# A change to a kernel

A Trainium2 kernel in raw Bass. Each change is traced through the code before it is run; then its result is given, and at the end why.

## The inputs

The reference program's inputs, by name, type and shape:

~~~text
L0_attn_hidden_states: float32 [4, 512, 256]
L0_attn_norm1_w: float32 [256]
L0_attn_in_proj_w: float32 [256, 1288]
L0_attn_conv_w: float32 [768, 4]
L0_attn_conv_b: float32 [768]
L0_attn_dt_bias: float32 [8]
L0_attn_A_log: float32 [8]
L0_attn_D_param: float32 [8]
L0_attn_mixer_norm_w: float32 [512]
L0_attn_out_proj_w: float32 [512, 256]
L0_attn_norm2_w: float32 [256]
L0_attn_gate_w: float32 [256, 704]
L0_attn_up_w: float32 [256, 704]
L0_attn_down_w: float32 [704, 256]
L0_ffn_gate_w: float32 [256, 8]
L0_ffn_w1: float32 [8, 256, 896]
L0_ffn_w2: float32 [8, 896, 256]
L0_ffn_w3: float32 [8, 256, 896]
~~~

## The kernel

This version passes the check below. Parts that the changes do not touch are left out, as marked.

~~~python
from contextlib import ExitStack
import numpy as np
import concourse.bass as bass
from concourse import mybir
P = 128
SEQS, SEQ = 4, 512
TOKENS = SEQS * SEQ
CH = SEQ // P
D = 256
KD = D // P
INNER = 512
HEADS, HD = 8, 64
STATE = 128
CONV = INNER + 2 * STATE
CB = CONV // P
TAPS = 4
PROJ = 2 * INNER + 2 * STATE + HEADS
INTER = 704
JB = -(-INTER // P)
REST = INTER - (JB - 1) * P
assert 2 * REST == P
E, TOP = 8, 2
M = 896
MB = M // P
HALF = M // 2
TILES = TOKENS * TOP // P + E - 1
LIST = TOKENS // P
SLOT_TILES = E * LIST + TILES - E - LIST + 1
EXPERT = 2 * KD * M + MB * D
EARLY = 2
assert EARLY % 2 == 0 and E % 2 == 0 and TILES % 2 == 1
LN_EPS, RMS_EPS = 1e-5, 1e-6
SERIES = 8
F32 = mybir.dt.float32
I32 = mybir.dt.int32
ALU = mybir.AluOpType
ACT = mybir.ActivationFunctionType
AX = mybir.AxisListType.X
C_ID, C_UPTO, C_AFTER, C_BEFORE, C_ONES = 0, P, 2 * P, 3 * P, 4 * P
C_RANK = 5 * P
C_LISTS = C_RANK + E
C_FULL = C_LISTS + E
C_TILE = C_FULL + LIST
C_ROW = C_TILE + TILES
C_TOKEN = C_ROW + 1
C_POW = C_TOKEN + SEQS * CH
N_CONST = C_POW + 4
V_N1, V_MN, V_N2 = 0, KD, KD + 4
V_CW = V_N2 + KD
V_CB = V_CW + CB * TAPS
V_DTB = V_CB + CB
V_ALOG = V_DTB + HEADS
V_D = V_ALOG + HEADS
N_VEC = V_D + HEADS
# ... lines 55 to 72 left out
class Steps:
    def __init__(self, eng, sem, length):
        self.eng, self.sem, self.length = eng, sem, length
    def start(self, n):
        self.n, self.k = n, 0
    def then(self, ins):
        self.k += 1
        assert self.k <= self.length
        ins.then_inc(self.sem, 1)
        self.eng.wait_ge(self.sem, self.n * self.length + self.k)
    def end(self):
        assert self.k == self.length, (self.k, self.length)
def nth(n, per, k):
    return n * per + (k + 1)
def build(nc, hidden, vecs, consts, empty, in_proj, out_proj, gate_w, up_w, down_w,
          router_w, w1, w2, w3, out):
    xn_rows = nc.dram_tensor("xn_rows", [TOKENS + P, D], F32).ap()
    lists = nc.dram_tensor("lists", [SLOT_TILES * P, 2], F32).ap()
    ctx = ExitStack()
    with ctx:
        def sem(name):
            return ctx.enter_context(nc.semaphore(name))
        COLS = 53200
        big = ctx.enter_context(nc.sbuf_tensor("big", [P, COLS], F32))
        at = [EARLY * EXPERT]
        def cols(*shape):
            n = int(np.prod(shape))
            a = at[0]
            at[0] += n
            assert at[0] <= COLS, at[0]
            v = big[:, a:a + n]
            if len(shape) == 2:
                v = v.rearrange("p (a b) -> p a b", b=shape[1])
            if len(shape) == 3:
                v = v.rearrange("p (a b c) -> p a b c", b=shape[1], c=shape[2])
            return v
# ... lines 109 to 127 left out
        SOON = at[0] // EXPERT
# ... lines 129 to 140 left out
        dec = cols(3, CH, HEADS)
        dtx, dta, dtu, dtd, dtr, dts, dts2, dtq, dtp, dtl, dtv, dA = (cols(CH, HEADS) for _ in range(12))
        st6 = cols(CH, 6)
        mv = cols(CH, 2)
        ve, rs, rr, t4a, t4b, cur_rs, ssy, ry, vy, ssh, rh, vh, ve2, rs2 = (cols(CH) for _ in range(14))
        cur_mv = cols(CH, 2)
        st6b = cols(CH, 6)
        mv2 = cols(CH, 2)
        late_end = at[0]
        at[0] = E * EXPERT
        moe_small = at[0]
        xg = cols(2, KD * P)
        xT = cols(KD, P)
        sa = cols(2, HALF)
        ha = cols(MB, P)
        hTs = cols(MB, P)
        ys = cols(D)
        at[0] = max(at[0], late_end)
        cst = cols(N_CONST)
        vec = cols(N_VEC)
        wr = cols(KD, E)
        aneg = cols(HEADS)
        zero = cols(D)
        lg, rd, re_, rp, req, rsc, o1, o2, rq, sel, rpos, radr, rt = (cols(CH, E) for _ in range(13))
        rmx, rsum, rrec, rm1, rm2, p1, p2, ps12, pr12 = (cols(CH) for _ in range(9))
        rec = cols(CH, TOP, 2)
        slotf = cols(CH, TOP)
        slot = cols(CH, TOP).bitcast(I32)
        rec_last = cols(CH, TOP, 2)
        slot_last = cols(CH, TOP).bitcast(I32)
        run = cols(E)
# ... lines 172 to 193 left out
        ones = cst[:, C_ONES:C_ONES + P]
        def expert_cols(e, off, n):
            return big[:, bass.ds(e * EXPERT + off, n)]
        ps = ctx.enter_context(nc.psum_tensor("ps", [P, 8 * 512], F32))
        def bank(k, n=1):
            return ps[:, k * 512:(k + n) * 512]
        small_in, win_in, wout_in, wout_scaled, rest_in, x_first, x_rest = map(sem, ("small_in", "win_in", "wout_in", "wout_scaled", "rest_in", "x_first", "x_rest"))
        early_in, expert_in, lists_in, zeroed, pads_out = map(sem, ("early_in", "expert_in", "lists_in", "zeroed", "pads_out"))
        aneg_exp, aneg_ready, run_zero, pad_zero = map(sem, ("aneg_exp", "aneg_ready", "run_zero", "pad_zero"))
        ln1_var, ln1_r, h_ready, hT_ps, hT0_taken, hT1_taken = map(sem, ("ln1_var", "ln1_r", "h_ready", "hT_ps", "hT0_taken", "hT1_taken"))
        cur_kept = sem("cur_kept")
        dt_ps, dt_taken, dt_abs, dt_exp, dA_ready, dec_ps, dec_taken = map(sem, ("dt_ps", "dt_taken", "dt_abs", "dt_exp", "dA_ready", "dec_ps", "dec_taken"))
        xbc_ps, tap_done, conv_taken, xc_ready = map(sem, ("xbc_ps", "tap_done", "conv_taken", "xc_ready"))
        z_ps, z_taken = map(sem, ("z_ps", "z_taken"))
        xs_ps, xs_taken, bg_ps, bg_taken, seg_ps, seg_taken = map(sem, ("xs_ps", "xs_taken", "bg_ps", "bg_taken", "seg_ps", "seg_taken"))
        mda_ready, xdt_ready, xdtd_ready, xsd_ready, em_ready = map(sem, ("mda_ready", "xdt_ready", "xdtd_ready", "xsd_ready", "em_ready"))
        off_ps, off_scaled, y_ps, y_taken, s_ps, s_taken, y3_ready, y4_ready, ssy_ready, ry_ready = map(sem, ("off_ps", "off_scaled", "y_ps", "y_taken", "s_ps", "s_taken", "y3_ready", "y4_ready", "ssy_ready", "ry_ready"))
        yT_ps, yT_taken, o_ps, o_taken, xh_ready, ssh_ready, rh_ready = map(sem, ("yT_ps", "yT_taken", "o_ps", "o_taken", "xh_ready", "ssh_ready", "rh_ready"))
        h2_ready, h2T_ps, h2T0_taken, h2T1_taken = map(sem, ("h2_ready", "h2T_ps", "h2T0_taken", "h2T1_taken"))
        gate_ps, gate_taken, up_ps, up_taken, down_ps, down_taken = map(sem, ("gate_ps", "gate_taken", "up_ps", "up_taken", "down_ps", "down_taken"))
        ln2_var, ln2_r, xn_ready, xn_out, x1_out = map(sem, ("ln2_var", "ln2_r", "xn_ready", "xn_out", "x1_out"))
        xnT_ps, xnT_taken, lg_ps, lg_taken = map(sem, ("xnT_ps", "xnT_taken", "lg_ps", "lg_taken"))
        route_d, route_e, sel_ready, pos_ps, pos_taken, rec_ready, rec_out = map(sem, ("route_d", "route_e", "sel_ready", "pos_ps", "pos_taken", "rec_ready", "rec_out"))
        ridx_ready, erow_ready, recg_in, rec0_in, recT_ps, ids_ready = map(sem, ("ridx_ready", "erow_ready", "recg_in", "rec0_in", "recT_ps", "ids_ready"))
        gidx_ready, sidx_ready, xT_ps, xT_taken = map(sem, ("gidx_ready", "sidx_ready", "xT_ps", "xT_taken"))
        xg_in = tuple(map(sem, ("xg0_in", "xg1_in")))
        a_ps, a_taken, b_ps, b_taken, eT_ps, eT0_taken, eT1_taken, yd_ps, yd_taken, y_added = map(sem, ("a_ps", "a_taken", "b_ps", "b_taken", "eT_ps", "eT0_taken", "eT1_taken", "yd_ps", "yd_taken", "y_added"))
        ln1_step, dt_step, conv_step, gm_step, s_step, a_step, ln2_step, route_step, half_step, table_step = map(sem, ("ln1_step", "dt_step", "conv_step", "gm_step", "s_step", "a_step", "ln2_step", "route_step", "half_step", "table_step"))
        pool_ln1, pool_ry, pool_rh = map(sem, ("pool_ln1", "pool_ry", "pool_rh"))
        ALL = slice(0, CH)
        HALVES = ((SEQS - 1, slice(0, CH // 2)), (SEQS, slice(CH // 2, CH)))
        def over_seqs(eng, body):
            body(0, False, True)
            with eng.Fori(1, SEQS - 1) as b:
                body(b, True, True)
            body(SEQS - 1, True, False)
        block = ctx.enter_context(nc.Block())
        @block.sync
        def _(sp):
            xv = hidden.rearrange("(t p) d -> p t d", p=P)
            sp.dma_start(x[:, 0:CH, :], xv[:, 0:CH, :]).then_inc(x_first, 16)
            sp.dma_start(cst, consts).then_inc(small_in, 16)
            sp.dma_start(vec, vecs).then_inc(small_in, 16)
            sp.dma_start(win, in_proj.rearrange("(k p) n -> p k n", p=P)).then_inc(win_in, 16)
            sp.dma_start(wout, out_proj.rearrange("(k p) n -> p k n", p=P)).then_inc(wout_in, 16)
            sp.dma_start(x[:, CH:, :], xv[:, CH:, :]).then_inc(x_rest, 16)
            for w, full_part, half_part in ((gate_w, wgate, 0), (up_w, wup, REST)):
                w = w.rearrange("(k p) n -> p k n", p=P)
                sp.dma_start(full_part, w[:, :, 0:INTER - REST]).then_inc(rest_in, 16)
                sp.dma_start(wlast[:, :, half_part:half_part + REST], w[:, :, INTER - REST:INTER]).then_inc(rest_in, 16)
            sp.dma_start(wdown[:, 0:JB - 1, :], down_w[0:(JB - 1) * P, :].rearrange("(k p) n -> p k n", p=P)).then_inc(rest_in, 16)
            sp.dma_start(wdown[P - REST:P, JB - 1, :], down_w[(JB - 1) * P:INTER, :]).then_inc(rest_in, 16)
            sp.dma_start(wr, router_w.rearrange("(k p) n -> p k n", p=P)).then_inc(rest_in, 16)
            sp.dma_start(lists, empty).then_inc(lists_in, 16)
            sp.wait_ge(zeroed, 1)
            sp.dma_start(xn_rows[TOKENS:, :], zero).then_inc(pads_out, 16)
            sp.dma_start(out[TOKENS:, :], zero).then_inc(pads_out, 16)
            def load_expert(e, done):
                a = e * EXPERT
                for w, off in ((w1, 0), (w3, KD * M)):
                    sp.dma_start(big[:, a + off:a + off + KD * M].rearrange("p (k n) -> p k n", k=KD),
                                 w[e].rearrange("(k p) n -> p k n", p=P)).then_inc(done, 16)
                sp.dma_start(big[:, a + 2 * KD * M:a + EXPERT].rearrange("p (k n) -> p k n", k=MB),
                             w2[e].rearrange("(k p) n -> p k n", p=P)).then_inc(done, 16)
            def load_next(e):
                if e > EARLY:
                    sp.wait_ge(expert_in, 48 * (e - EARLY))
                load_expert(e, expert_in)
            for e in range(EARLY):
                load_expert(e, early_in)
            x1_rows = out[0:TOKENS, :].rearrange("(t p) d -> p t d", p=P)
            xn_tiles = xn_rows[0:TOKENS, :].rearrange("(t p) d -> p t d", p=P)
            def body(b, prev, nxt):
                sp.wait_ge(down_taken, nth(b, CH, CH - 1))
                sp.dma_start(x1_rows[:, bass.ds(b * CH, CH), :], x[:, bass.ds(b * CH, CH), :]).then_inc(x1_out, 16)
                sp.wait_ge(xn_ready, nth(b, 1, 0) if nxt else SEQS + 1)
                sp.dma_start(xn_tiles[:, bass.ds(b * CH, CH), :], xn).then_inc(xn_out, 16)
            body(0, False, True)
            with sp.Fori(1, SEQS - 1) as b:
                body(b, True, True)
            sp.wait_ge(o_taken, SEQS * CH)
            sp.wait_ge(ssy_ready, SEQS * CH)
            for e in range(EARLY, SOON):
                load_next(e)
            body(SEQS - 1, True, False)
            sp.wait_ge(x1_out, 16 * SEQS)
            sp.wait_ge(xn_out, 16 * SEQS)
            sp.wait_ge(lg_ps, SEQS + 1)
            sp.wait_ge(rec_out, 16 * CH * TOP * SEQS)
            sp.dma_start(rec0, lists[0:P, :]).then_inc(rec0_in, 16)
            for half in range(2):
                sp.wait_ge(xg_in[half], 16)
            for e in range(SOON, E):
                load_next(e)
            sp.wait_ge(pads_out, 32)
            sp.wait_ge(lists_in, 16)
        @block.tensor
        def _(pe):
            mm = nc.tensor.matmul
            def transposed(out_ap, in_ap, n=P):
                return nc.tensor.transpose(out_ap, in_ap, ident[0:n, 0:n])
            def hT_(n):
                pe.wait_ge(h_ready, nth(n, 1, 0))
                for k in range(KD):
                    for t in range(CH):
                        last = transposed(bank(2 + k)[:, t * P:(t + 1) * P], h[:, t, k * P:(k + 1) * P])
                    last.then_inc(hT_ps, 1)
            def dt_(n):
                pe.wait_ge(hT0_taken, nth(n, 1, 0))
                pe.wait_ge(hT1_taken, nth(n, 1, 0))
                for t in range(CH):
                    for k in range(KD):
                        last = mm(bank(1)[:, t * HEADS:(t + 1) * HEADS], hT[:, k, t * P:(t + 1) * P],
                                  win[:, k, PROJ - HEADS:PROJ], start=(k == 0), stop=(k == KD - 1))
                last.then_inc(dt_ps, 1)
            def dec_(n):
                pe.wait_ge(dA_ready, nth(n, 1, 0))
                for i, tri in enumerate((tri_after, tri_upto, ones)):
                    last = mm(bank(1)[:, i * CH * HEADS:(i + 1) * CH * HEADS], tri,
                              dA.rearrange("p a b -> p (a b)"), start=True, stop=True)
                last.then_inc(dec_ps, 1)
            def xbc_(n, j):
                if j >= 2:
                    pe.wait_ge(conv_taken, nth(n, CB, j - 2))
                for k in range(KD):
                    last = mm(bank(4 + j % 2), win[:, k, INNER + j * P:INNER + (j + 1) * P], hT[:, k, :],
                              start=(k == 0), stop=(k == KD - 1))
                last.then_inc(xbc_ps, 1)
            def z_(b, t):
                if t >= 2:
                    pe.wait_ge(z_taken, nth(b, CH, t - 2))
                elif t == 1:
                    pe.wait_ge(dec_taken, nth(b, 1, 0))
                for k in range(KD):
                    last = mm(bank(t % 2), hT[:, k, t * P:(t + 1) * P], win[:, k, 0:INNER],
                              start=(k == 0), stop=(k == KD - 1))
                last.then_inc(z_ps, 1)
            def front(b, c, prev):
# ... lines 332 to 344 left out
                transposed(bank(3)[:, 0:P], xc[:, 4, l])
                mm(bank(3)[:, P:2 * P], xc[:, 4, l], xc[:, 5, l], start=True, stop=True).then_inc(bg_ps, 1)
            def seg_(b, c, prev):
                pe.wait_ge(mda_ready, nth(b, CH, c))
                if c > 0:
                    pe.wait_ge(seg_taken, nth(b, CH, c - 1))
                else:
                    pe.wait_ge(conv_taken, nth(b, CB, CB - 1))
                for i in range(2):
                    last = mm(bank(4 + i), tri_after, mda[:, c % 2, i * 512:(i + 1) * 512], start=True, stop=True)
                last.then_inc(seg_ps, 1)
            def back(b, c, prev):
# ... lines 357 to 360 left out
                else:
                    pe.wait_ge(y_taken, nth(b, CH, c - 1))
                    pe.wait_ge(s_taken, nth(b, CH - 1, c - 1))
                    mm(bank(7), xc[:, 5, l], st, start=True, stop=True).then_inc(off_ps, 1)
                pe.wait_ge(em_ready, nth(b, CH, c))
                pe.wait_ge(xdt_ready, nth(b, CH, c))
# ... lines 367 to 370 left out
                if c < CH - 1:
                    pe.wait_ge(xdtd_ready, nth(b, CH - 1, c))
                    if c == 0 and not prev:
                        pe.wait_ge(z_taken, CH)
                    mm(bank(1), bg[:, c % 2, 0:P], xdtd[:, c % 2, :], start=True, stop=True).then_inc(s_ps, 1)
            def yT_(b, c):
                pe.wait_ge(y4_ready, nth(b, CH, c))
                if c > 0:
                    pe.wait_ge(o_taken, nth(b, CH, c - 1))
                for j in range(4):
                    last = transposed(bank(0)[:, j * P:(j + 1) * P], yb[:, c % 2, j * P:(j + 1) * P])
                last.then_inc(yT_ps, 1)
            def out_(b, c):
                pe.wait_ge(yT_taken, nth(b, CH, c))
                if isinstance(b, int) and b == 0 and c == 0:
                    pe.wait_ge(wout_scaled, 1)
                for k in range(4):
                    last = mm(bank(0)[:, 0:D], yTs[:, k, :], wout[:, k, :], start=(k == 0), stop=(k == 3))
                last.then_inc(o_ps, 1)
            def xnT_(n, t, b):
                if t == 0:
                    pe.wait_ge(xn_ready, nth(n, 1, 0))
                if t < CH - 1:
                    pe.wait_ge(xs_taken, nth(b, CH, t + 1))
                for k in range(KD):
                    last = transposed(bank(2)[:, k * P:(k + 1) * P], xn[:, t, k * P:(k + 1) * P])
                last.then_inc(xnT_ps, 1)
            def logits(n, t, b):
                pe.wait_ge(xnT_taken, nth(n, CH, t))
                pe.wait_ge(bg_taken, nth(b, CH, min(t + 1, CH - 1)))
                for k in range(KD):
                    last = mm(bank(3)[:, D + t * E:D + (t + 1) * E], xnT[:, k, :], wr[:, k, :], start=(k == 0), stop=(k == KD - 1))
                if t == CH - 1:
                    last.then_inc(lg_ps, 1)
            def positions(n, ts=ALL):
                pe.wait_ge(sel_ready, nth(n, 1, 0))
                s = sel[:, ts, :].rearrange("p a b -> p (a b)")
                to = slice(ts.start * E, ts.stop * E)
                mm(bank(6)[:, to], tri_before, s, start=True, stop=True)
                mm(bank(6)[:, CH * E:][:, to], ones, s, start=True, stop=True).then_inc(pos_ps, 1)
            def turn_half(part):
                n, ts = HALVES[part]
                pe.wait_ge(xn_ready, n + 1)
                if part == 1:
                    pe.wait_ge(xnT_taken, (SEQS - 1) * CH + 1)
                for k in range(KD):
                    for t in range(ts.start, ts.stop):
                        last = transposed(bank(2 + k)[:, t * P:(t + 1) * P], xn[:, t, k * P:(k + 1) * P])
                last.then_inc(xnT_ps, 1)
            def half_logits(part):
                n, ts = HALVES[part]
                pe.wait_ge(xnT_taken, (SEQS - 1) * CH + 1 + part)
                for t in range(ts.start, ts.stop):
                    for k in range(KD):
                        last = mm(bank(4 + part)[:, t * E:(t + 1) * E], h2T[:, k, t * P:(t + 1) * P], wr[:, k, :],
                                  start=(k == 0), stop=(k == KD - 1))
                last.then_inc(lg_ps, 1)
# ... lines 428 to 452 left out
            def mlp_down(b, t):
# ... lines 454 to 457 left out
                for j in range(JB):
                    if t == 0 and j == JB - 1:
                        if isinstance(b, int) and b == 0:
                            pe.wait_ge(pad_zero, 2)
                        pe.wait_ge(up_taken, nth(b, JB, j))
                    last = mm(bank(t % 2)[:, 0:D], hid[:, j, t * P:(t + 1) * P], wdown[:, j, :],
                              start=(j == 0), stop=(j == JB - 1))
                last.then_inc(down_ps, 1)
# ... lines 466 to 473 left out
            for t in range(CH):
                xbc_(0, t + 2)
                z_(0, t)
            seg_(0, 0, False)
            front(0, 0, False)
            def body(b, prev, nxt):
                for c in range(CH):
# ... lines 481 to 533 left out
                for j in range(JB):
# ... lines 535 to 537 left out
                    if nxt and j == JB - 2:
                        seg_(b + 1, 0, True)
                if nxt:
                    front(b + 1, 0, True)
                for t in range(CH):
                    mlp_down(b, t)
# ... lines 544 to 560 left out
            pe.wait_ge(ids_ready, 1)
            pe.wait_ge(early_in, 48 * EARLY)
            def xT_(pair, half):
                pe.wait_ge(xg_in[half], 16 * (pair + 1))
                for k in range(KD):
                    last = transposed(bank(6)[:, k * P:(k + 1) * P], xg[:, half, k * P:(k + 1) * P])
                last.then_inc(xT_ps, 1)
            def expert_of(i):
                return pe.value_load(erow[0:1, bass.ds(i, 1)], min_val=0, max_val=E - 1)
            def up(e, off, bk, done):
                for k in range(KD):
                    for n in range(2):
                        last = mm(bank(bk + n)[:, 0:HALF], xT[:, k, :], expert_cols(e, off + k * M + n * HALF, HALF),
                                  start=(k == 0), stop=(k == KD - 1))
                last.then_inc(done, 1)
            def hT_turn(i):
                pe.wait_ge(b_taken, i + 1)
                for j in range(MB):
                    last = transposed(bank(4, 2)[:, j * P:(j + 1) * P], ha[:, j, :])
                last.then_inc(eT_ps, 1)
            def down(i, e, first=False):
                pe.wait_ge(eT0_taken, i + 1)
                pe.wait_ge(eT1_taken, i + 1)
                if not first:
                    pe.wait_ge(yd_taken, i)
                for j in range(MB):
                    last = mm(bank(7)[:, 0:D], hTs[:, j, :], expert_cols(e, 2 * KD * M + j * D, D),
                              start=(j == 0), stop=(j == MB - 1))
                last.then_inc(yd_ps, 1)
            def tile(pair, half, prev, nxt, second=False):
                i = pair * 2 + half
                e = expert_of(i)
                if prev:
                    e_down = expert_of(i - 1)
                pe.wait_ge(xT_taken, i + 1)
                if prev:
                    pe.wait_ge(a_taken, i)
                up(e, 0, 0, a_ps)
                if prev:
                    hT_turn(i - 1)
                up(e, KD * M, 2, b_ps)
                if nxt:
                    xT_(pair + half, 1 - half)
                if prev:
                    down(i - 1, e_down, second)
            xT_(0, 0)
            tile(0, 0, False, True)
            tile(0, 1, True, True, True)
            with pe.Fori(EARLY // 2, E // 2) as pair:
                for half in range(2):
                    pe.wait_ge(expert_in, 48 * (pair * 2 + (half - (EARLY - 1))))
                    tile(pair, half, True, True)
            with pe.Fori(E // 2, TILES // 2) as pair:
                for half in range(2):
                    tile(pair, half, True, True)
            tile(TILES // 2, 0, True, False)
            hT_turn(TILES - 1)
            down(TILES - 1, expert_of(TILES - 1))
        @block.scalar
        def _(act):
            A = nc.scalar.activation
            act.wait_ge(small_in, 32)
            A(aneg, vec[:, V_ALOG:V_ALOG + HEADS], ACT.Exp).then_inc(aneg_exp, 1)
            def hT0(n):
                act.wait_ge(hT_ps, nth(n, 2, 0))
                A(hT[:, 0, :], bank(2), ACT.Copy, scale=vec[:, V_N1:V_N1 + 1]).then_inc(hT0_taken, 1)
            def dt_e(n):
                act.wait_ge(dt_abs, nth(n, 1, 0))
                A(dtu, dta, ACT.Exp, scale=-1.0).then_inc(dt_exp, 1)
            def dec_e(n):
                act.wait_ge(dec_ps, nth(n, 1, 0))
                A(dec.rearrange("p a b c -> p (a b c)"), bank(1)[:, 0:3 * CH * HEADS], ACT.Exp).then_inc(dec_taken, 1)
            def tap(n, j):
                act.wait_ge(xbc_ps, nth(n, CB, j))
                w = V_CW + j * TAPS + TAPS - 1
                A(xc[:, j, :], bank(4 + j % 2), ACT.Identity, scale=vec[:, w:w + 1],
                  bias=vec[:, V_CB + j:V_CB + j + 1]).then_inc(tap_done, 1)
            def conv_silu(n, j):
                act.wait_ge(conv_taken, nth(n, CB, j))
                A(xc[:, j, :], xc[:, j, :], ACT.Silu).then_inc(xc_ready, 1)
            def decay(b, c):
                act.wait_ge(seg_ps, nth(b, CH, c))
                A(em[:, c % 2, :], bank(4, 2), ACT.Exp).then_inc(seg_taken, 1)
            def front(b, c):
                act.wait_ge(xs_ps, nth(b, CH, c))
                if not (isinstance(b, int) and b == 0 and c == 0):
                    act.wait_ge(xdt_ready, b * CH + c)
                    act.wait_ge(xsd_ready, b * CH + c)
                A(xs, bank(2), ACT.Copy).then_inc(xs_taken, 1)
                act.wait_ge(bg_ps, nth(b, CH, c))
                A(bg[:, c % 2, :], bank(3)[:, 0:2 * P], ACT.Copy).then_inc(bg_taken, 1)
            def x_D(b, c):
                act.wait_ge(xs_taken, nth(b, CH, c))
                if not (isinstance(b, int) and b == 0 and c < 2):
                    act.wait_ge(y_taken, b * CH + c - 1)
                for hh in range(HEADS):
                    q = slice(hh * HD, (hh + 1) * HD)
                    last = A(xsd[:, c % 2, q], xs[:, q], ACT.Copy, scale=vec[:, V_D + hh:V_D + hh + 1])
                last.then_inc(xsd_ready, 1)
            def z_silu(b, t):
                act.wait_ge(z_ps, nth(b, CH, t))
                A(sz[:, t, :], bank(t % 2), ACT.Silu).then_inc(z_taken, 1)
            def yT_copy(b, c):
                act.wait_ge(yT_ps, nth(b, CH, c))
                A(yTs.rearrange("p a b -> p (a b)"), bank(0), ACT.Copy).then_inc(yT_taken, 1)
            def xnT_copy(n, t):
                act.wait_ge(xnT_ps, nth(n, CH, t))
                A(xnT.rearrange("p k n -> p (k n)"), bank(2)[:, 0:D], ACT.Copy).then_inc(xnT_taken, 1)
            def logits_copy(n):
                act.wait_ge(lg_ps, nth(n, 1, 0))
                A(lg.rearrange("p a b -> p (a b)"), bank(3)[:, D:D + CH * E], ACT.Copy).then_inc(lg_taken, 1)
            def square_y(b, c):
                act.wait_ge(y4_ready, nth(b, CH, c))
                A(junk_y, yb[:, c % 2, :], ACT.Square, accum_out=ssy[:, c:c + 1]).then_inc(ssy_ready, 1)
            def square_h(b, c):
                act.wait_ge(o_taken, nth(b, CH, c))
                if not (isinstance(b, int) and b == 0 and c == 0):
                    act.wait_ge(ssh_ready, b * CH + c)
                A(junk_h, h1[:, c, :], ACT.Square, accum_out=ssh[:, c:c + 1]).then_inc(ssh_ready, 1)
            def route_exp(n):
                act.wait_ge(route_d, nth(n, 1, 0))
                A(re_, rd, ACT.Exp).then_inc(route_e, 1)
# ... lines 683 to 695 left out
            def body(b, prev, nxt):
# ... lines 697 to 736 left out
                act.wait_ge(h2T_ps, nth(b, 2, 0))
                A(h2T[:, 0, :], bank(6), ACT.Copy, scale=vec[:, V_N2:V_N2 + 1]).then_inc(h2T0_taken, 1)
                if nxt:
                    conv_silu(b + 1, 2)
# ... lines 741 to 752 left out
                        decay(b + 1, 0)
                if nxt:
                    front(b + 1, 0)
            over_seqs(act, body)
            for part, (n, ts) in enumerate(HALVES):
                q = slice(ts.start * P, ts.stop * P)
                act.wait_ge(xnT_ps, (SEQS - 1) * CH + 1 + part)
                A(h2T[:, :, q], bank(2, 2).rearrange("p (k n) -> p k n", k=KD)[:, :, q], ACT.Copy).then_inc(xnT_taken, 1)
                act.wait_ge(lg_ps, n + 1)
                A(lg[:, ts, :].rearrange("p a b -> p (a b)"), bank(4 + part)[:, ts.start * E:ts.stop * E], ACT.Copy).then_inc(lg_taken, 1)
                act.wait_ge(route_d, n + 1)
                A(re_[:, ts, :], rd[:, ts, :], ACT.Exp).then_inc(route_e, 1)
            def xT_copy(i):
                act.wait_ge(xT_ps, i + 1)
                A(xT.rearrange("p k n -> p (k n)"), bank(6)[:, 0:D], ACT.Copy).then_inc(xT_taken, 1)
            def turn_tail(i):
                act.wait_ge(eT_ps, i + 1)
                A(hTs[:, 4:MB, :].rearrange("p a b -> p (a b)"), bank(5)[:, 0:(MB - 4) * P], ACT.Copy).then_inc(eT1_taken, 1)
            def tile(i, prev, nxt):
                act.wait_ge(a_ps, i + 1)
                if prev:
                    act.wait_ge(b_taken, i)
                A(sa, bank(0, 2).rearrange("p (a b) -> p a b", a=2)[:, :, 0:HALF], ACT.Silu).then_inc(a_taken, 1)
                if prev:
                    turn_tail(i - 1)
                if nxt:
                    xT_copy(i + 1)
            xT_copy(0)
            tile(0, False, True)
            with act.Fori(1, TILES - 1) as i:
                tile(i, True, True)
            tile(TILES - 1, True, False)
            turn_tail(TILES - 1)
        @block.vector
        def _(v):
            V = nc.vector
            idle = cols(8)
            def pass_wait(k):
                V.memset(idle[:, k:k + 1], 0.0)
            ln1 = Steps(v, ln1_step, 2)
            dts_ = Steps(v, dt_step, 6 + SERIES)
            conv = Steps(v, conv_step, TAPS - 2)
            rt_ = Steps(v, route_step, 25)
            half_rt = Steps(v, half_step, 23)
            tab = Steps(v, table_step, 11)
            def ln1_stats(n):
                if isinstance(n, int) and n == 0:
                    v.wait_ge(x_first, 16)
# ... lines 801 to 810 left out
            def ln1_h(n):
                v.wait_ge(ln1_r, nth(n, 1, 0))
                for t in range(CH):
                    last = V.tensor_scalar(h[:, t, :], x[:, bass.ds(n * CH + t, 1), :].rearrange("p a d -> p (a d)"),
                                           mv[:, t, 0:1], rr[:, t:t + 1], ALU.subtract, ALU.mult)
                last.then_inc(h_ready, 1)
            def hT1(n):
                v.wait_ge(hT_ps, nth(n, 2, 1))
                V.tensor_scalar(hT[:, 1, :], bank(3), vec[:, V_N1 + 1:V_N1 + 2], None, ALU.mult).then_inc(hT1_taken, 1)
            def dt_abs_(n):
                v.wait_ge(dt_ps, nth(n, 1, 0))
                V.tensor_tensor(dtx, bank(1)[:, 0:CH * HEADS].rearrange("p (a b) -> p a b", b=HEADS),
                                vec[:, V_DTB:V_DTB + HEADS].unsqueeze(1).to_broadcast([P, CH, HEADS]), ALU.add).then_inc(dt_taken, 1)
                v.wait_ge(dt_taken, nth(n, 1, 0))
                V.scalar_tensor_tensor(dta, dtx, -1.0, dtx, ALU.mult, ALU.max).then_inc(dt_abs, 1)
# ... lines 826 to 842 left out
            def conv_taps(n, j):
                conv.start(n * CB + j)
                v.wait_ge(tap_done, nth(n, CB, j))
                for s in range(1, TAPS):
                    w = V_CW + j * TAPS + TAPS - 1 - s
                    last = V.scalar_tensor_tensor(xc[:, j, s:SEQ], bank(4 + j % 2)[:, 0:SEQ - s], vec[:, w:w + 1],
                                                  xc[:, j, s:SEQ], ALU.mult, ALU.add)
                    if s < TAPS - 1:
                        conv.then(last)
                conv.end()
                last.then_inc(conv_taken, 1)
            def heads(a):
                return a.rearrange("p (h q) -> p h q", h=HEADS)
            def over_head(a, n=HD):
                return a.unsqueeze(2).to_broadcast([P, HEADS, n])
            def front(b, c):
                v.wait_ge(bg_taken, nth(b, CH, c))
                V.tensor_tensor(gm[:, c % 2, :], bg[:, c % 2, P:2 * P], tri_upto, ALU.mult).then_inc(gm_step, 1)
                v.wait_ge(gm_step, nth(b, CH, c))
                v.wait_ge(seg_taken, nth(b, CH, c))
                V.tensor_tensor(heads(em[:, c % 2, :]), heads(em[:, c % 2, :]),
                                gm[:, c % 2, :].unsqueeze(1).to_broadcast([P, HEADS, P]), ALU.mult).then_inc(em_ready, 1)
            def off(b, c):
                v.wait_ge(off_ps, nth(b, CH - 1, c - 1))
                V.tensor_tensor(heads(yb[:, c % 2, :]), heads(bank(7)), over_head(dec[:, 1, c, :]), ALU.mult).then_inc(off_scaled, 1)
                if c < CH - 1:
                    V.tensor_tensor(heads(st), heads(st), over_head(dec[:, 2, c, :]), ALU.mult).then_inc(s_step, 1)
            def y_(b, c):
                v.wait_ge(y_ps, nth(b, CH, c))
                if c == 0:
                    v.wait_ge(xsd_ready, nth(b, CH, c))
                    V.tensor_tensor(yb[:, 0, :], xsd[:, 0, :], bank(6), ALU.add).then_inc(y_taken, 1)
                else:
                    v.wait_ge(y3_ready, nth(b, CH - 1, c - 1))
                    V.tensor_tensor(yb[:, c % 2, :], yb[:, c % 2, :], bank(6), ALU.add).then_inc(y_taken, 1)
            def state(b, c):
                if c == 0:
                    v.wait_ge(s_ps, nth(b, CH - 1, c))
                    V.tensor_copy(st, bank(1)).then_inc(s_taken, 1)
                elif c < CH - 1:
                    v.wait_ge(s_step, nth(b, CH - 2, c - 1))
                    v.wait_ge(s_ps, nth(b, CH - 1, c))
                    V.tensor_tensor(st, st, bank(1), ALU.add).then_inc(s_taken, 1)
            def decayed_x(b, c):
                v.wait_ge(xdt_ready, nth(b, CH, c))
                if c == 0:
                    v.wait_ge(dec_taken, nth(b, 1, 0))
                V.tensor_tensor(heads(xdtd[:, c % 2, :]), heads(xdt[:, c % 2, :]), over_head(dec[:, 0, c, :]), ALU.mult).then_inc(xdtd_ready, 1)
            def h1_(b, c):
                V.tensor_scalar(ab, x[:, bass.ds(b * CH + c, 1), :].rearrange("p a d -> p (a d)"),
                                cur_mv[:, c, 0:1], cur_rs[:, c:c + 1], ALU.subtract, ALU.mult).then_inc(a_step, 1)
                v.wait_ge(a_step, nth(b, CH, c))
                v.wait_ge(o_ps, nth(b, CH, c))
                v.wait_ge(ry_ready, nth(b, CH, c))
                V.scalar_tensor_tensor(h1[:, c, :], bank(0)[:, 0:D], ry[:, c:c + 1], ab, ALU.mult, ALU.add).then_inc(o_taken, 1)
                v.wait_ge(o_taken, nth(b, CH, c))
                xt = x[:, bass.ds(b * CH + c, 1), :].rearrange("p a d -> p (a d)")
                V.tensor_tensor(xt, xt, h1[:, c, :], ALU.add).then_inc(xh_ready, 1)
            def xn_(n, ts=ALL, seq=None):
                v.wait_ge(ln2_r, nth(n, 1, 0))
                seq = n if seq is None else seq
                if not (isinstance(seq, int) and seq == 0):
                    v.wait_ge(xn_out, 16 * seq)
                for t in range(ts.start, ts.stop):
                    last = V.tensor_scalar(xn[:, t, :], x[:, bass.ds(seq * CH + t, 1), :].rearrange("p a d -> p (a d)"),
                                           mv2[:, t, 0:1], rs2[:, t:t + 1], ALU.subtract, ALU.mult)
                last.then_inc(xn_ready, 1)
            def over_e(a, ts):
                return a[:, ts].unsqueeze(2).to_broadcast([P, ts.stop - ts.start, E])
            def over_t(a, ts):
                return a.unsqueeze(1).to_broadcast([P, ts.stop - ts.start, E])
            def route_max(n, ts=ALL, first=0, steps=rt_):
                steps.start(n - first)
                v.wait_ge(lg_taken, nth(n, 1, 0))
                steps.then(V.tensor_reduce(rmx[:, ts], lg[:, ts, :], AX, ALU.max))
                V.tensor_tensor(rd[:, ts, :], lg[:, ts, :], over_e(rmx, ts), ALU.subtract).then_inc(route_d, 1)
            def pick(p, most, o, m, ts, steps):
                steps.then(V.tensor_reduce(most[:, ts], p[:, ts, :], AX, ALU.max))
                steps.then(V.tensor_tensor(req[:, ts, :], p[:, ts, :], over_e(most, ts), ALU.is_equal))
                steps.then(V.tensor_tensor(rsc[:, ts, :], req[:, ts, :], over_t(cst[:, C_RANK:C_RANK + E], ts), ALU.mult))
                steps.then(V.tensor_reduce(m[:, ts], rsc[:, ts, :], AX, ALU.max))
                steps.then(V.tensor_tensor(o[:, ts, :], rsc[:, ts, :], over_e(m, ts), ALU.is_equal))
# ... lines 925 to 956 left out
            def add_mlp(b, t):
                xt = x[:, bass.ds(b * CH + t, 1), :].rearrange("p a d -> p (a d)")
                v.wait_ge(down_ps, nth(b, CH, t))
                V.tensor_tensor(xt, xt, bank(t % 2)[:, 0:D], ALU.add).then_inc(down_taken, 1)
                v.wait_ge(down_taken, nth(b, CH, t))
                pass_wait(1)
                V.bn_stats(st6b[:, t, :], xt).then_inc(ln2_step, 1)
            def ln2_stats(b, ts, bns, before=0):
                v.wait_ge(ln2_step, b * (CH + 1) + bns + before)
                pass_wait(2)
                for t in range(ts.start, ts.stop):
                    last = V.bn_aggr(mv2[:, t, :], st6b[:, t, :])
                last.then_inc(ln2_step, 1)
                v.wait_ge(ln2_step, b * (CH + 1) + bns + before + 1)
                V.tensor_scalar_add(ve2[:, ts], mv2[:, ts, 1], LN_EPS).then_inc(ln2_var, 1)
# ... lines 972 to 1076 left out
            tab.then(V.tensor_tensor(gn[:, 0:E - 1], ge[:, 0:E - 1], nt[:, 0:E - 1], ALU.mult))
            tab.then(V.tensor_reduce(scol, gn[:, 0:E - 1], AX, ALU.add))
            tab.then(V.tensor_reduce(ecol, ge[:, 0:E - 1], AX, ALU.add))
            tab.then(V.tensor_scalar(rcol, ecol, float(LIST), cst[:, C_ROW:C_ROW + 1], ALU.mult, ALU.add))
            V.tensor_tensor(ridx, rcol, scol, ALU.subtract).then_inc(ridx_ready, 1)
            tab.then(V.tensor_tensor(ge_row[0:1, :, 0:E - 1],
                                     upto[0:1, 0:E - 1].unsqueeze(1).to_broadcast([1, TILES, E - 1]),
                                     cst[0:1, C_TILE:C_TILE + TILES].unsqueeze(2).to_broadcast([1, TILES, E - 1]), ALU.is_le))
            tab.then(V.tensor_reduce(erowf[0:1, :], ge_row[0:1, :, 0:E - 1], AX, ALU.add))
            tab.end()
            V.tensor_copy(erow[0:1, :], erowf[0:1, :]).then_inc(erow_ready, 1)
            v.wait_ge(recT_ps, 1)
            V.tensor_copy(ids, bank(7)[:, 0:TILES])
            V.tensor_copy(wts, bank(7)[:, TILES:2 * TILES]).then_inc(ids_ready, 1)
            v.wait_ge(ids_ready, 1)
            def turn_head(i):
                v.wait_ge(eT_ps, i + 1)
                V.tensor_copy(hTs[:, 0:4, :].rearrange("p a b -> p (a b)"), bank(4)).then_inc(eT0_taken, 1)
            def weigh(i, first=False):
                v.wait_ge(yd_ps, i + 1)
                if not first:
                    v.wait_ge(y_added, 16 * i)
                V.tensor_scalar(ys, bank(7)[:, 0:D], wts[:, bass.ds(i, 1)], None, ALU.mult).then_inc(yd_taken, 1)
            def tile(i, prev, second=False):
                if prev:
                    turn_head(i - 1)
                v.wait_ge(b_ps, i + 1)
                v.wait_ge(a_taken, i + 1)
                V.tensor_tensor(ha.rearrange("p a b -> p (a b)").rearrange("p (a b) -> p a b", a=2), sa,
                                bank(2, 2).rearrange("p (a b) -> p a b", a=2)[:, :, 0:HALF], ALU.mult).then_inc(b_taken, 1)
                if prev:
                    weigh(i - 1, second)
            tile(0, False)
            tile(1, True, True)
            with v.Fori(2, TILES) as i:
                tile(i, True)
            turn_head(TILES - 1)
            weigh(TILES - 1)
        @block.gpsimd
        def _(g):
            G = nc.gpsimd
            idle = cols(8)
            def pass_wait(k):
                G.tensor_tensor(idle[:, k:k + 1], half[:, 0:1], half[:, 0:1], ALU.add)
            half = cst[:, C_POW:C_POW + 4]
            g_ln1 = Steps(g, pool_ln1, 4)
            def heads(a):
                return a.rearrange("p (h q) -> p h q", h=HEADS)
            def over_head(a, n=HD):
                return a.unsqueeze(2).to_broadcast([P, HEADS, n])
            def ln1_scale(n):
                g.wait_ge(ln1_var, nth(n, 1, 0))
                g_ln1.start(n)
                g_ln1.then(G.tensor_tensor(rs, ve, half, ALU.pow))
                g_ln1.then(G.tensor_tensor(t4a, rs, rs, ALU.mult))
                g_ln1.then(G.tensor_tensor(t4b, t4a, mv[:, :, 1], ALU.mult))
                pass_wait(0)
            def rms_scale(n):
                G.tensor_scalar(t4a, t4b, 1.0, RMS_EPS, ALU.mult, ALU.add).then_inc(pool_rh, 1)
                g.wait_ge(pool_rh, nth(n, 1, 0))
                g_ln1.then(G.tensor_tensor(t4b, t4a, half, ALU.pow))
                g_ln1.end()
                G.tensor_tensor(rr, rs, t4b, ALU.mult).then_inc(ln1_r, 1)
            def masked_dA(n, c):
                g.wait_ge(dA_ready, nth(n, 1, 0))
                if not (isinstance(n, int) and n == 0 and c < 2):
                    g.wait_ge(seg_ps, n * CH + c - 1)
                G.tensor_tensor(heads(mda[:, c % 2, :]), tri_upto.unsqueeze(1).to_broadcast([P, HEADS, P]),
                                over_head(dA[:, c, :], P), ALU.mult).then_inc(mda_ready, 1)
            def scaled_x(b, c):
                g.wait_ge(xs_taken, nth(b, CH, c))
                G.tensor_tensor(heads(xdt[:, c % 2, :]), heads(xs), over_head(dtv[:, c, :]), ALU.mult).then_inc(xdt_ready, 1)
            def plus_x_D(b, c):
                g.wait_ge(xsd_ready, nth(b, CH, c))
                g.wait_ge(off_scaled, nth(b, CH - 1, c - 1))
                G.tensor_tensor(yb[:, c % 2, :], yb[:, c % 2, :], xsd[:, c % 2, :], ALU.add).then_inc(y3_ready, 1)
            def gated(b, c):
                g.wait_ge(y_taken, nth(b, CH, c))
                if c == 0:
                    g.wait_ge(z_taken, nth(b, CH, CH - 1))
                G.tensor_tensor(yb[:, c % 2, :], yb[:, c % 2, :], sz[:, c, :], ALU.mult).then_inc(y4_ready, 1)
            def scale_y(b, c):
                g.wait_ge(ssy_ready, nth(b, CH, c))
                pass_wait(1)
                G.tensor_scalar(vy[:, c:c + 1], ssy[:, c:c + 1], 1.0 / INNER, RMS_EPS, ALU.mult, ALU.add).then_inc(pool_ry, 1)
                g.wait_ge(pool_ry, nth(b, CH + 1, c))
                G.tensor_tensor(ry[:, c:c + 1], vy[:, c:c + 1], half[:, 0:1], ALU.pow).then_inc(ry_ready, 1)
            def scatter(n, ts=ALL, slots=slot, recs=rec):
                g.wait_ge(lists_in, 16)
                g.wait_ge(rec_ready, nth(n, 1, 0))
                if not isinstance(n, int):
                    pass_wait(2)
                for t in range(ts.start, ts.stop):
                    for k in range(TOP):
                        G.indirect_dma_start(lists, bass.IndirectOffsetOnAxis(ap=slots[:, t, k:k + 1], axis=0),
                                             recs[:, t, k, :], None).then_inc(rec_out, 16)
# ... lines 1173 to 1181 left out
            def body(b, prev, nxt):
# ... lines 1183 to 1199 left out
                g.wait_ge(pool_ry, nth(b, CH + 1, CH))
                G.tensor_tensor(rh, vh, half, ALU.pow).then_inc(rh_ready, 1)
                if nxt:
                    masked_dA(b + 1, 0)
# ... lines 1204 to 1208 left out
                for n, ts in ([(b, ALL)] if nxt else HALVES):
                    g.wait_ge(ln2_var, nth(n, 1, 0))
                    G.tensor_tensor(rs2[:, ts], ve2[:, ts], half[:, ts], ALU.pow).then_inc(ln2_r, 1)
            over_seqs(g, body)
            for n, ts in HALVES:
# ... lines 1214 to 1220 left out
            g.wait_ge(pads_out, 32)
            def gather(i, odd, first=False):
                at_half = gidx[:, odd:odd + 1]
                G.tensor_copy(at_half, rec0[:, 0:1] if first else ids[:, bass.ds(i, 1)]).then_inc(gidx_ready, 1)
                g.wait_ge(gidx_ready, i + 1)
                pass_wait(4)
                G.indirect_dma_start(xg[:, odd, :], None, xn_rows, bass.IndirectOffsetOnAxis(ap=at_half, axis=0)).then_inc(xg_in[odd], 16)
            def add_rows(i, first=False):
                g.wait_ge(yd_taken, i + 1)
                if not first:
                    g.wait_ge(y_added, 16 * i)
                    pass_wait(5)
                G.tensor_copy(sidx, ids[:, bass.ds(i, 1)]).then_inc(sidx_ready, 1)
                g.wait_ge(sidx_ready, i + 1)
                pass_wait(6)
                G.indirect_dma_start(out, bass.IndirectOffsetOnAxis(ap=sidx, axis=0), ys, None,
                                     compute_op=ALU.add, bounds_check=TOKENS + P - 1, oob_is_err=True).then_inc(y_added, 16)
            g.wait_ge(rec0_in, 16)
            gather(0, 0, True)
# ... lines 1240 to 1258 left out
            for i in range(TILES - 4, TILES):
                add_rows(i)
            g.wait_ge(y_added, 16 * TILES)
_VECTORS = ("L0_attn_norm1_w", "L0_attn_mixer_norm_w", "L0_attn_norm2_w")
def kernel(**inputs):
# ... lines 1264 to 1266 left out
    def down_partitions(v):
        return v.reshape(-1, P).T
    def all_partitions(v):
        return np.broadcast_to(v[None, :], (P, v.shape[0]))
# ... lines 1271 to 1284 left out
    args = [nc.dram_tensor(k, v.shape, mybir.dt.from_np(v.dtype), kind="ExternalInput").ap() for k, v in arrays.items()]
    out = nc.dram_tensor("out_rows", (TOKENS + P, D), F32, kind="ExternalOutput").ap()
# ... lines 1287 to 1290 left out
~~~

## The check

Each version is built for the chip and then run in the instruction-level simulator with its race detector on. The run must end, and the outputs must be finite and agree with the reference within bounds. A version can fail by a data race, a semaphore race, a deadlock, NaN or inf, wrong values, a read of memory that it has not written, or a refusal by the build. The simulator fills memory that was never written with NaN and refuses most reads of bytes that still belong to an earlier tile.

## Change 1, to the kernel above

~~~diff
--- before.py
+++ after.py
@@ -22,6 +22,7 @@
 E, TOP = 8, 2
 M = 896
 MB = M // P
+SQ = 32
 HALF = M // 2
 TILES = TOKENS * TOP // P + E - 1
 LIST = TOKENS // P
@@ -153,7 +154,7 @@
         xT = cols(KD, P)
         sa = cols(2, HALF)
         ha = cols(MB, P)
-        hTs = cols(MB, P)
+        hTs = cols(2, MB * P)
         ys = cols(D)
         at[0] = max(at[0], late_end)
         cst = cols(N_CONST)
@@ -217,7 +218,7 @@
         ridx_ready, erow_ready, recg_in, rec0_in, recT_ps, ids_ready = map(sem, ("ridx_ready", "erow_ready", "recg_in", "rec0_in", "recT_ps", "ids_ready"))
         gidx_ready, sidx_ready, xT_ps, xT_taken = map(sem, ("gidx_ready", "sidx_ready", "xT_ps", "xT_taken"))
         xg_in = tuple(map(sem, ("xg0_in", "xg1_in")))
-        a_ps, a_taken, b_ps, b_taken, eT_ps, eT0_taken, eT1_taken, yd_ps, yd_taken, y_added = map(sem, ("a_ps", "a_taken", "b_ps", "b_taken", "eT_ps", "eT0_taken", "eT1_taken", "yd_ps", "yd_taken", "y_added"))
+        a_ps, a_taken, b_ps, b_taken, hT_turned, yd_ps, yd_taken, y_added = map(sem, ("a_ps", "a_taken", "b_ps", "b_taken", "hT_turned", "yd_ps", "yd_taken", "y_added"))
         ln1_step, dt_step, conv_step, gm_step, s_step, a_step, ln2_step, route_step, half_step, table_step = map(sem, ("ln1_step", "dt_step", "conv_step", "gm_step", "s_step", "a_step", "ln2_step", "route_step", "half_step", "table_step"))
         pool_ln1, pool_ry, pool_rh = map(sem, ("pool_ln1", "pool_ry", "pool_rh"))
         ALL = slice(0, CH)
@@ -573,18 +574,12 @@
                         last = mm(bank(bk + n)[:, 0:HALF], xT[:, k, :], expert_cols(e, off + k * M + n * HALF, HALF),
                                   start=(k == 0), stop=(k == KD - 1))
                 last.then_inc(done, 1)
-            def hT_turn(i):
-                pe.wait_ge(b_taken, i + 1)
-                for j in range(MB):
-                    last = transposed(bank(4, 2)[:, j * P:(j + 1) * P], ha[:, j, :])
-                last.then_inc(eT_ps, 1)
-            def down(i, e, first=False):
-                pe.wait_ge(eT0_taken, i + 1)
-                pe.wait_ge(eT1_taken, i + 1)
+            def down(i, half, e, first=False):
+                pe.wait_ge(hT_turned, i + 1)
                 if not first:
                     pe.wait_ge(yd_taken, i)
                 for j in range(MB):
-                    last = mm(bank(7)[:, 0:D], hTs[:, j, :], expert_cols(e, 2 * KD * M + j * D, D),
+                    last = mm(bank(7)[:, 0:D], hTs[:, half, j * P:(j + 1) * P], expert_cols(e, 2 * KD * M + j * D, D),
                               start=(j == 0), stop=(j == MB - 1))
                 last.then_inc(yd_ps, 1)
             def tile(pair, half, prev, nxt, second=False):
@@ -597,12 +592,12 @@
                     pe.wait_ge(a_taken, i)
                 up(e, 0, 0, a_ps)
                 if prev:
-                    hT_turn(i - 1)
+                    pe.wait_ge(b_taken, i)
                 up(e, KD * M, 2, b_ps)
                 if nxt:
                     xT_(pair + half, 1 - half)
                 if prev:
-                    down(i - 1, e_down, second)
+                    down(i - 1, 1 - half, e_down, second)
             xT_(0, 0)
             tile(0, 0, False, True)
             tile(0, 1, True, True, True)
@@ -614,8 +609,7 @@
                 for half in range(2):
                     tile(pair, half, True, True)
             tile(TILES // 2, 0, True, False)
-            hT_turn(TILES - 1)
-            down(TILES - 1, expert_of(TILES - 1))
+            down(TILES - 1, 0, expert_of(TILES - 1))
         @block.scalar
         def _(act):
             A = nc.scalar.activation
@@ -765,16 +759,11 @@
             def xT_copy(i):
                 act.wait_ge(xT_ps, i + 1)
                 A(xT.rearrange("p k n -> p (k n)"), bank(6)[:, 0:D], ACT.Copy).then_inc(xT_taken, 1)
-            def turn_tail(i):
-                act.wait_ge(eT_ps, i + 1)
-                A(hTs[:, 4:MB, :].rearrange("p a b -> p (a b)"), bank(5)[:, 0:(MB - 4) * P], ACT.Copy).then_inc(eT1_taken, 1)
             def tile(i, prev, nxt):
                 act.wait_ge(a_ps, i + 1)
                 if prev:
                     act.wait_ge(b_taken, i)
                 A(sa, bank(0, 2).rearrange("p (a b) -> p a b", a=2)[:, :, 0:HALF], ACT.Silu).then_inc(a_taken, 1)
-                if prev:
-                    turn_tail(i - 1)
                 if nxt:
                     xT_copy(i + 1)
             xT_copy(0)
@@ -782,7 +771,6 @@
             with act.Fori(1, TILES - 1) as i:
                 tile(i, True, True)
             tile(TILES - 1, True, False)
-            turn_tail(TILES - 1)
         @block.vector
         def _(v):
             V = nc.vector
@@ -1089,28 +1077,32 @@
             V.tensor_copy(ids, bank(7)[:, 0:TILES])
             V.tensor_copy(wts, bank(7)[:, TILES:2 * TILES]).then_inc(ids_ready, 1)
             v.wait_ge(ids_ready, 1)
-            def turn_head(i):
-                v.wait_ge(eT_ps, i + 1)
-                V.tensor_copy(hTs[:, 0:4, :].rearrange("p a b -> p (a b)"), bank(4)).then_inc(eT0_taken, 1)
+            def turned(i, half):
+                v.wait_ge(b_taken, i + 1)
+                for q in range(P // SQ):
+                    for c in range(P // SQ):
+                        last = V.transpose(hTs[c * SQ:(c + 1) * SQ, half, :].rearrange("p (j t) -> p j t", j=MB)[:, :, q * SQ:(q + 1) * SQ],
+                                           ha[q * SQ:(q + 1) * SQ, :, c * SQ:(c + 1) * SQ])
+                last.then_inc(hT_turned, 1)
             def weigh(i, first=False):
                 v.wait_ge(yd_ps, i + 1)
                 if not first:
                     v.wait_ge(y_added, 16 * i)
                 V.tensor_scalar(ys, bank(7)[:, 0:D], wts[:, bass.ds(i, 1)], None, ALU.mult).then_inc(yd_taken, 1)
-            def tile(i, prev, second=False):
-                if prev:
-                    turn_head(i - 1)
+            def tile(i, half, prev, second=False):
                 v.wait_ge(b_ps, i + 1)
                 v.wait_ge(a_taken, i + 1)
                 V.tensor_tensor(ha.rearrange("p a b -> p (a b)").rearrange("p (a b) -> p a b", a=2), sa,
                                 bank(2, 2).rearrange("p (a b) -> p a b", a=2)[:, :, 0:HALF], ALU.mult).then_inc(b_taken, 1)
+                turned(i, half)
                 if prev:
                     weigh(i - 1, second)
-            tile(0, False)
-            tile(1, True, True)
-            with v.Fori(2, TILES) as i:
-                tile(i, True)
-            turn_head(TILES - 1)
+            tile(0, 0, False)
+            tile(1, 1, True, True)
+            with v.Fori(1, TILES // 2) as pair:
+                for half in range(2):
+                    tile(pair * 2 + half, half, True)
+            tile(TILES - 1, 0, True)
             weigh(TILES - 1)
         @block.gpsimd
         def _(g):
~~~

### Trace

1. The diff in order.
 - `SQ = 32` is new.
 - `hTs` becomes `cols(2, MB * P)`, 896 to 1792 columns, and `ys` after it moves.
 - `eT_ps`, `eT0_taken`, `eT1_taken` go; `hT_turned` comes.
 - PE: `hT_turn` is removed, `down` takes `half` and waits `hT_turned`; `tile` keeps a `b_taken` wait; the tail calls `down(TILES - 1, 0, ...)`.
 - ACT: `turn_tail` is removed. Banks 4 and 5 are unused in this phase.
 - DVE: `turned(i, half)` issues 16 transposes from `ha` to `hTs`; the loop runs over pairs.

2. Space. EXPERT = 2*2*896 + 7*256 = 5376, so `moe_small` = 43008. Then xg 512, xT 256, sa 896, ha 896, hTs 1792, ys 256 give 47616 (46720 before). `at[0] = max(at[0], late_end)` absorbs growth if `late_end` is larger. The printed columns after it come to about 1590, against 53200 - 47616 = 5584. Lines 172 to 193 are left out, so the total cannot be formed, but no printed line shows an overflow.

3. Does the longer `hTs` (45568 to 47360) or the moved `ys` (47360 to 47616) land on live late buffers? DVE first writes `hTs` after `b_ps` 1 and `a_taken` 1. `b_ps` 1 follows all earlier PE work. It needs `xT_`, which needs `xg_in[0]`, a gather issued after `rec0_in`. SP loads `rec0` only after `x1_out`, `xn_out` and `rec_out` are full. ACT's `a_taken` 1 follows its earlier work, and Pool reaches the gather after its sequence work. Expert loads end at 43008. The old users of those columns are done.

4. Index map of the transpose. `ha` is [token, j, feature]. For q = 1, c = 2, the input is `ha[32:64, :, 64:96]`, shape [32, 7, 32]. The output is partitions 64:96 of the half, viewed "p (j t)", columns 32:64 of each j, shape [32, 7, 32]. Each 32-column run is one block, so `hTs[64+f, half, j*128+32+t]` = `ha[32+t, j, 64+f]`. `down` reads `hTs[:, half, j * P:(j + 1) * P]` as the stationary operand, features on partitions and tokens on columns. The 4 x 4 loop covers all 128 x 128 per j, so every byte PE reads has been written.

5. Legality. The Trainium skill's VectorE page gives the engine a transpose in 32 x 32 blocks, SBUF to SBUF; both free sizes here are 7*32 = 224 and both starts are multiples of 32 partitions. There is one tensor input, so the two-input quadrant hang cannot arise although input and output quadrants differ. The skill does not say that fp32 is refused for it. All steps after dim 0 stay inside the partition.

6. Read after write on `ha`. The multiply increments `b_taken`; `turned` begins with `v.wait_ge(b_taken, i + 1)`. For i = 0 it needs 1, for i = 20 it needs 21, for i = 38 it needs 39. DVE alone increments it, once a tile. The same-engine wait that the skill demands for such a read is present.

7. Write after read on `ha`: can the multiply of tile i overwrite it under the transposes of tile i - 1? The DVE order is multiply(i-1), 16 transposes, `weigh(i-2)`, waits, multiply(i). No wait in between covers the transposes: PE waits `hT_turned` only in `down(i-1)`, after `b_ps` of tile i. The order therefore rests on the queue. The VectorE page says that the next op does not start until the pipe empties in the held case, while warning that this is no visibility fence for a read after a write. Here the earlier op reads and the later writes, with the `weigh` instruction also between from tile 2 on. The multiply starts in quadrant 0 and reads `sa` at quadrant 0, whereas the last op before it writes at quadrant 0 too. An earlier op consumes its input in strict FIFO order before a later op's result emerges. This is benign on an in-order engine; how the race detector ranks it is the remaining uncertainty.

8. Reuse of `hTs`. Tile 2 writes half 0, last read by `down(0, 0)`. DVE's `weigh(0)` sits in `tile(1)` and waits `yd_ps` 1, the completion of that `down`. Tile 20 likewise follows `weigh(18)`, which waits `yd_ps` 19. Tile 38 follows `weigh(36)`, waiting for 37. Closed by `v.wait_ge(yd_ps, i + 1)`.

9. Does PE see all sixteen transposes? Only `last` increments, but DVE is FIFO and one increment follows the sixteenth. `down(i - 1, 1 - half, ...)` in tile 2 reads half 1 for tile 1, and in tile 3 half 0 for tile 2. DVE wrote tile 1 with half 1 and tile 2 with half 0, so the parities agree. The final `down(38, 0)` matches `tile(TILES - 1, 0, True)`.

10. Loop counts. TILES = 4096/128 + 7 = 39. DVE does 0, 1, then pairs 1 to 18 for tiles 2 to 37, then 38. `hT_turned` ends at 39 and the last `down` waits 39. `weigh` covers 0 to 37 inside tiles and 38 at the tail.

11. Waits removed with `hT_turn`. The `b_taken` wait guarded `ha` and also banks 2 and 3 before `up(e, KD * M, 2, b_ps)`. `pe.wait_ge(b_taken, i)` is kept before that `up`. Banks 0 and 1 keep `a_taken`; `sa` keeps ACT's `b_taken` wait. Bank 7 keeps `yd_taken`. Bank 6 is rewritten after PE's `xT_taken` wait, and `xT` is copied only after a transpose that follows both `up` calls.

12. Cycle test. In tile i PE needs `b_taken` i, given in DVE tile i-1. `down(i-1)` needs `hT_turned` i, given before `weigh(i-2)` in that same DVE tile, and `yd_taken` i-1 from `weigh(i-2)`, whose `yd_ps` i-1 comes from PE tile i-1. DVE tile i waits `b_ps` i+1, which PE gives before `down(i-1)`. `weigh` waits `y_added`, which Pool gives after the previous `yd_taken`. No loop closes.

13. Weighing. Indices, counts, buffer reuse and waits close. The riskiest new access is the transpose output into `hTs`, closed by `yd_ps` two tiles earlier. The unwaited same-engine overwrite of `ha` rests on FIFO order, and is the main doubt, followed by the unseen columns and the transpose's operand form. The forecast is a pass.

Verdict before the run: it passes the check (chance of passing: 75 in 100).

### Result

The version failed with a data race.

~~~text
RaceCondition: Single-core race (core 0)
WRITE(big) without proper synchronization with prior op READ(big) which is DVE instruction #685, but this WRITE is only synchronized with DVE instructions through #684.
Prior Instruction I-4107 : DVE StreamTranspose wait:S[b_taken]>=1 out=[dt.float32@big_set+45568:[[53200, 32], [128, 7], [1, 32]]] in=[dt.float32@big_set+44672:[[53200, 32], [128, 7], [1, 32]]] 
Current Instruction I-4125 : DVE TensorTensor wait:S[a_taken]>=2 out=[dt.float32@big_set+44672:[[53200, 128], [1, 896]]] in=[dt.float32@big_set+43776:[[53200, 128], [1, 896]], dt.float32@ps_set+1024:[[4096, 128], [512, 2], [1, 448]]] op=AluOpType.mult  update:S[b_taken]++1
~~~

## Trying a fix

Step 7 names it: I-4125, tile 1's multiply, overwrites `ha` (44672), which I-4107, DVE #685 of `turned(0, 0)`, reads; `b_taken` 1 covers DVE only through #684. Queue order does not count. Each multiply after the first must wait `hT_turned`, which the sixteenth transpose increments.

~~~diff
--- before.py
+++ after.py
@@ -1091,4 +1091,6 @@
                 V.tensor_scalar(ys, bank(7)[:, 0:D], wts[:, bass.ds(i, 1)], None, ALU.mult).then_inc(yd_taken, 1)
             def tile(i, half, prev, second=False):
+                if prev:
+                    v.wait_ge(hT_turned, i)
                 v.wait_ge(b_ps, i + 1)
                 v.wait_ge(a_taken, i + 1)
~~~

Tile i now waits for `hT_turned` at i, the count after the transposes of tile i - 1, so the overwrite of `ha` is ordered for tiles 1 to 38. DVE itself issues those increments earlier, so no cycle arises, and later increments come after the wait. No column or count changes. What remains is a second fault that the early stop hid, such as the values of the strided transposes or a space clash in left-out lines; a pass is more likely. Chance of passing: 86 in 100.

The patched version passed the check.

The run confirms that ordering each later multiply after the preceding transposes removes the reported race, and that nothing hidden behind it fails the check; the patched version was not run on a chip. The patch cures the fault with a real completion wait and keeps the whole change. If the VectorE page's model of held instructions is right, the chip already ordered each multiply after those transposes, and the wait adds only the semaphore path that the check asks for. The printed code shows no second place to mend.

## Why change 1 failed

The rule that decides the case is the checker's, shown by its message: here the multiply's write after the transpose's read on the Vector engine needs a semaphore path or an explicit drain, and queue order does not count. Before the change PE read `ha`, and `turn_head(i - 1)` with `v.wait_ge(eT_ps, i + 1)` stood before the multiply as that path.

On a chip, not run, likely only the checker objects. The VectorE page's model holds an instruction whose start quadrant differs from the last one. The last transpose (q = 3, c = 3) reads and writes quadrant 3; the multiply reads `sa` and writes `ha` from quadrant 0, so it would start after all earlier ones finish. From tile 2 on, `weigh` is held the same way. The page calls this a model.

The trace in hindsight. Step 7 found the exact pair and even wrote "No wait in between covers the transposes", then closed it as "benign on an in-order engine". It left the race detector's view of queue order open as "the remaining uncertainty" and still forecast a pass; step 13's "buffer reuse and waits close" is false for `ha`. The printed code gave a warning: the engine often waits on its own signals, as in `v.wait_ge(b_taken, i + 1)` in `turned`. Step 11 listed the waits removed on PE's side and missed the one on DVE's side.

Step 7 also says that the last op before the multiply "writes at quadrant 0 too". For tile 1 that is false: `tile(0, 0, False)` has no `weigh`, so the last op is the transpose into partitions 96:128. That difference is what makes the multiply held in the page's model. From tile 2 on the statement is right, but there `weigh` itself is held.

The "about 1590" columns in step 2 are the sum up to `run`. The two printed `idle = cols(8)` add 16, which makes 1606 and is still far below 5584.

To carry over. When a buffer's reader moves onto the engine that rewrites the buffer, look for a semaphore wait covering the last read before the next write, and ask what the removed cross-engine wait protected; this checker does not accept Vector queue order for it.
